# A change to a kernel

A Trainium2 kernel in raw Bass. Each change is traced through the code before it is run; then its result is given, and at the end why.

## The inputs

From the reference program:

~~~python
kernel_name = 'mk_prb_d2_jaxref_r4_85ad11'
~~~

The reference program's inputs, by name, type and shape:

~~~text
L0_attn_encodings: float32 [8, 1024, 256]
L0_attn_attn_W: float32 [256, 768]
L0_attn_attn_b: float32 [768]
L0_attn_out_W: float32 [256, 256]
L0_attn_out_b: float32 [256]
L0_ffn_router_w: float32 [256, 8]
L0_ffn_router_b: float32 [8]
L0_ffn_expert_w: float32 [8, 256, 256]
L0_ffn_expert_b: float32 [8, 256]
L1_attn_W1: float32 [512, 256]
L1_attn_b1: float32 [512]
L1_attn_W2: float32 [256, 512]
L1_attn_b2: float32 [256]
L1_attn_Wq: float32 [256, 256]
L1_attn_Wk: float32 [256, 256]
L1_attn_Wv: float32 [256, 256]
L1_attn_Wo: float32 [256, 256]
L1_ffn_W_exp: float32 [256, 1024]
L1_ffn_b_exp: float32 [1024]
L1_ffn_up_weights: float32 [10, 512, 2, 2]
L1_ffn_up_bias: float32 [1024]
L1_ffn_down_weights: float32 [10, 512, 2, 2]
L1_ffn_W_con: float32 [1024, 256]
L1_ffn_b_con: float32 [256]
L1_ffn_down_bias: float32 [256]
~~~

## The kernel

This version passes the check below. Parts that the changes do not touch are left out, as marked.

~~~python
from contextlib import ExitStack
import numpy as np
import concourse.bass as bass
from concourse import mybir
F32 = mybir.dt.float32
BF16 = mybir.dt.bfloat16
ALU = mybir.AluOpType
ACT = mybir.ActivationFunctionType
AX = mybir.AxisListType.X
P = 128
NB, T, D = 8, 1024, 256
H, HS = 16, 16
QH = 4
NQ = H // QH
TT = T // P
KC = D // P
NE = 8
FH = 1024
HT = FH // P
MH = 2 * D
MT = MH // P
STAGES = 10
HALF = 512
BLK = HS
Q_ORDER = (0, 0, 1, 0, 2, 1)
K_ORDER = (0, 1, 0, 2, 0, 1)
SROWS = BLK * len(Q_ORDER)
MROWS = 3
SCALE = HS ** -0.5
NEG = -1.0e30
BIG = 3.0e38
VC = HS + 1
LN_EPS = 1e-5
EPS = 1e-6
class Counter:
    def __init__(self, sem):
        self.sem, self.n = sem, 0
    def add(self, by):
        self.n += by
        return self, self.n
class Lane:
    def __init__(self, name, counter):
        self.name, self.counter, self.queue, self.known = name, counter, [], {}
    def wait(self, *marks):
        for m in marks:
            if m is None:
                continue
            counter, value = m
            if self.known.get(id(counter), 0) < value:
                self.known[id(counter)] = value
                self.queue.append(lambda eng, s=counter.sem, v=value: eng.wait_ge(s, v))
    def do(self, fn, *marks, done=None, by=1, signal=True):
        self.wait(*marks)
        if not signal:
            self.queue.append(lambda eng: fn(eng))
            return None
        counter = done or self.counter
        mark = counter.add(by)
        self.queue.append(lambda eng, s=counter.sem: fn(eng).then_inc(s, by))
        return mark
    def run(self, eng):
        for step in self.queue:
            step(eng)
def two_layers(nc, ctx, a, out):
    def sb(name, shape, dt=F32):
        return ctx.enter_context(nc.sbuf_tensor(name, shape, dt))
    def bank(name):
        return ctx.enter_context(nc.psum_tensor(name, [P, HALF], F32))
    def sem(name):
        return Counter(ctx.enter_context(nc.semaphore(name)))
    pe = Lane("pe", sem("pe_done"))
    act = Lane("act", sem("act_done"))
    dve = Lane("dve", sem("dve_done"))
    pool = Lane("pool", sem("pool_done"))
    sp = Lane("sp", None)
    pe_scores, pe_max = sem("pe_scores"), sem("pe_max")
    act_exp, dve_max = sem("act_exp"), sem("dve_max")
    weights_in = sem("weights_in")
    def load(dst, src, counter, *marks):
        return sp.do(lambda e: e.dma_start(dst, src), *marks, done=counter, by=16)
    max_bank = [bank("max0"), bank("max1")]
    score_bank = [bank("score0"), bank("score1")]
    pv_bank = [bank("pv0"), bank("pv1")]
    chain_bank, bulk_bank = bank("chain"), bank("bulk")
    max_free, score_free, pv_free = [None, None], [None, None], [None, None]
# ... lines 86 to 109 left out
    normT = sb("normT", [P, KC, T])
# ... lines 111 to 123 left out
    rstd = sb("rstd", [P, TT])
    recip = sb("recip", [P, 4, QH])
    logit = sb("logit", [P, TT, NE])
    lwork = sb("lwork", [P, TT, NE])
    lmax, lsum = sb("lmax", [P, TT]), sb("lsum", [P, TT])
    gate_w = [sb(f"gate_w{i}", [P, TT, NE]) for i in range(2)]
    gateT = sb("gateT", [NE, T])
    x1_dram = nc.dram_tensor("x1_scratch", [NB, P, TT, D], F32, kind="Internal").ap()
    bf_w = metric[:, :, :].rearrange("p a b -> p (a b)").rearrange("p (c j) -> p c j", c=4)
    bf_t = hid[:, :].rearrange("p (c j) -> p c j", c=4)
    bias_row, dbias = normT[0:1, 0, :], normT[0:1, 1, 0:D]
    def bcast(ap, n, p=P):
        return ap.rearrange("(o n) -> o n", o=1).to_broadcast((p, n))
    W = {}
    def weight(name, dst, src):
        W[name] = load(dst, src, weights_in)
# ... lines 140 to 181 left out
    one = pool.do(lambda e: e.memset(ones_row[:], 1.0), causal_ready)
    pool.wait(one)
    consts.append(pool.do(lambda e: e.memset(power[:, 0, :], -0.5)))
    consts.append(pool.do(lambda e: e.memset(power[:, 1, :], 0.5)))
    for n in range(NE):
        consts.append(pool.do(lambda e, n=n: e.memset(first_wins[:, :, n:n + 1], float(NE - n))))
# ... lines 188 to 190 left out
        consts.append(pool.do(lambda e, i=i: e.memset(values[i][:, :, :, HS:VC], 1.0)))
# ... lines 192 to 196 left out
    pv_free = [pv_clear, pv_clear]
    blocks = [(0, 0), (0, 1)]
# ... lines 199 to 201 left out
    NBL = len(blocks)
    NP_ = NBL * NQ
    srcT_ready, values_ready, normT_ready, metric_ready = {}, {}, {}, {}
# ... lines 205 to 210 left out
    state = {"parts_read": None, "rest_read": None, "gated_read": None, "turned_read": None,
             "mpart": None, "hid_read": None, "normT_read": None, "metric_read": [None, None],
             "x1": {}, "ffn": None, "experts": [None, None], "gateT_read": None,
             "gate_read": [None, None], "recip": None, "metric_hold": None}
    expert_in = [sem("expert_in0"), sem("expert_in1")]
    heads_out = {}
    def mm(bk, lhsT, rhs, start, stop, *marks, done=False, counter=None):
        return pe.do(lambda e: e.matmul(bk, lhsT, rhs, start=start, stop=stop), *marks,
                     signal=done, done=counter)
    def small_op(lane, fn, *marks):
        return lane.do(fn, *marks)
    def transpose_block(src, src_ready, dst, dst_free):
        last = None
# ... lines 224 to 237 left out
    def norm_job(bi):
        layer, b = blocks[bi]
# ... lines 240 to 264 left out
        S = lambda i: small[:, i, :]
# ... lines 266 to 308 left out
    def values_job(bi):
        layer, _ = blocks[bi]
        buf = bi % 2
        w = w0v if layer == 0 else w1v
        for t in range(0, TT, 2):
            for i in range(2):
                for c in range(KC):
                    m = mm(chain_bank[:, i * D:(i + 1) * D], srcT[buf][:, c, (t + i) * P:(t + i + 1) * P],
                           w[:, c, :], c == 0, c == KC - 1, free["chain"], srcT_ready[bi], all_weights,
                           done=(i == 1 and c == KC - 1))
            yield True
            view = values[buf][:, t:t + 2, :, 0:HS]
            src = chain_bank[:].rearrange("p (t h d) -> p t h d", t=2, h=H)
            if layer == 0:
                last = dve.do(lambda e, view=view, src=src: e.tensor_tensor(
                    view, src, b0v[:].rearrange("p (o h d) -> p o h d", o=1, h=H).to_broadcast((P, 2, H, HS)), ALU.add),
                    m, values_read[buf], ready, all_weights)
            else:
                last = act.do(lambda e, view=view, src=src: e.copy(view, src), m, values_read[buf], ready)
            free["chain"] = last
            yield False
        values_ready[bi] = last
        srcT_read[buf] = m
    def router_job(bi):
        buf = bi % 2
        G = gate_w[buf]
        for t in range(TT):
            for c in range(KC):
                m = mm(chain_bank[:, t * NE:(t + 1) * NE], srcT[buf][:, c, t * P:(t + 1) * P], rw[:, c, :],
                       c == 0, c == KC - 1, free["chain"], srcT_ready[bi], all_weights,
                       done=(t == TT - 1 and c == KC - 1))
        srcT_read[buf] = m
        yield True
        rb_all = rb[:].rearrange("p (o n) -> p o n", o=1).to_broadcast((P, TT, NE))
        lg = dve.do(lambda e: e.tensor_tensor(logit[:], chain_bank[:, 0:TT * NE].rearrange(
            "p (t n) -> p t n", t=TT), rb_all, ALU.add), m, all_weights)
        free["chain"] = lg
        yield False
        mx = dve.do(lambda e: e.tensor_reduce(lmax[:], logit[:], AX, ALU.max), lg)
        bc = lambda v: v[:].rearrange("p (t o) -> p t o", o=1).to_broadcast((P, TT, NE))
        sh = dve.do(lambda e: e.tensor_tensor(lwork[:], logit[:], bc(lmax), ALU.subtract), mx)
        ex = act.do(lambda e: e.activation(logit[:], lwork[:], ACT.Exp), sh)
        eq = dve.do(lambda e: e.tensor_scalar(lwork[:], lwork[:], 0.0, None, ALU.is_equal), ex)
        eq = dve.do(lambda e: e.tensor_tensor(lwork[:], lwork[:], first_wins[:], ALU.mult), eq, ready)
        fm = dve.do(lambda e: e.tensor_reduce(lmax[:], lwork[:], AX, ALU.max), eq)
        yield False
        oh = dve.do(lambda e: e.tensor_tensor(lwork[:], lwork[:], bc(lmax), ALU.is_equal), fm)
        sm = dve.do(lambda e: e.tensor_reduce(lsum[:], logit[:], AX, ALU.add), ex)
        sm = dve.do(lambda e: e.reciprocal(lsum[:], lsum[:]), sm)
        gw = dve.do(lambda e: e.tensor_tensor(G[:], lwork[:], bc(lsum), ALU.mult), oh, sm, state["gate_read"][buf])
        state["gate_ready", bi] = gw
        yield False
    def experts_job(bi):
        buf = bi % 2
        for ex in range(NE):
            s = ex % 2
            win = load(w_expert[s][:], a["expert_w"][ex], expert_in[s], state["experts"][s])
            for t in range(0, TT, 2):
                for i in range(2):
                    for c in range(KC):
                        m = mm(bulk_bank[:, i * D:(i + 1) * D], srcT[buf][:, c, (t + i) * P:(t + i + 1) * P],
                               w_expert[s][:, c, :], c == 0, c == KC - 1, free["bulk"], win,
                               srcT_ready[bi], done=(i == 1 and c == KC - 1))
                state["experts"][s] = m
                yield True
                for i in range(2):
                    key = ("moe", bi, t + i)
                    last = dve.do(lambda e, i=i, t=t, ex=ex: e.scalar_tensor_tensor(
                        out=acc[buf][:, t + i, :], in0=bulk_bank[:, i * D:(i + 1) * D],
                        scalar=gate_w[buf][:, t + i, ex:ex + 1], in1=acc[buf][:, t + i, :],
                        op0=ALU.mult, op1=ALU.add), m, state["gate_ready", bi], state.get(key))
                    state[key] = last
                free["bulk"] = last
                yield False
        srcT_read[buf] = m
        acc_ready[bi] = last
    def quad_job(n):
        bi, quad = divmod(n, NQ)
        layer, _ = blocks[bi]
# ... lines 388 to 391 left out
        for half in range(2):
            cols = slice(half * HALF, (half + 1) * HALF)
            for c in range(KC):
                m = mm(chain_bank[:], w[:, c, quad, :], srcT[buf][:, c, cols], c == 0, c == KC - 1,
                       free["chain"], srcT_ready[bi], all_weights, done=(c == KC - 1))
            yield True
            if layer == 0:
                bias = b0qk[:, quad:quad + 1]
                hi = act.do(lambda e, cols=cols, bias=bias: e.activation(
                    part[0][:, cols], chain_bank[:], ACT.Identity, bias=bias), m, state["parts_read"], all_weights)
                r = dve.do(lambda e, cols=cols, bias=bias: e.scalar_tensor_tensor(
# ... lines 403 to 405 left out
            else:
# ... lines 407 to 410 left out
                state["metric_read"][quad // 2] = a1
                pe.wait(a1)
                free["chain"] = a2
                hi = dve.do(lambda e, cols=cols: e.tensor_copy(part[0][:, cols], gated[:]), a1, a2, state["parts_read"])
# ... lines 415 to 431 left out
    def metric_job(bi):
        hidden = hid[:].rearrange("p (m n) -> p m n", m=MT)
        for half in range(2):
            cols = slice(half * HALF, (half + 1) * HALF)
            for mt in range(MT):
                for c in range(KC):
                    m = mm(bulk_bank[:], wm1[:, c, mt * P:(mt + 1) * P], normT[:, c, cols], c == 0, c == KC - 1,
                           free["bulk"], normT_ready[bi], all_weights, done=(c == KC - 1))
                yield True
                th = act.do(lambda e, mt=mt: e.activation(hidden[:, mt, :], bulk_bank[:], ACT.Tanh,
                                                          bias=bm1[:, mt:mt + 1]), m, state["hid_read"], state["bm1_ready"])
                free["bulk"] = th
                yield False
            for pair in range(2):
                for kt in range(MT):
                    m = mm(bulk_bank[:], wm2[:, kt, pair, :], hidden[:, kt, :], kt == 0, kt == MT - 1,
                           free["bulk"], th, done=(kt == MT - 1))
                yield True
                g = metric[:, pair, cols]
                t2 = act.do(lambda e, g=g, pair=pair: e.activation(g, bulk_bank[:], ACT.Tanh, bias=bm2[:, pair:pair + 1]),
                            m, state["metric_read"][pair], state["metric_hold"])
                free["bulk"] = t2
                metric_ready[bi, pair] = dve.do(lambda e, g=g, pair=pair: e.tensor_scalar(
                    g, g, 0.1, eta[:, pair:pair + 1], ALU.mult, ALU.add), t2, ready)
                yield False
            state["hid_read"] = m
        state["normT_read"] = m
    def ffn_job(bi, quarters):
        buf = bi % 2
        Q = T // 4
        hidden = hid[:].rearrange("p (h n) -> p h n", h=HT)
        for q in quarters:
            cols = slice(q * Q, (q + 1) * Q)
            for ht in range(0, HT, 2):
                for i in range(2):
                    for c in range(KC):
                        m = mm(bulk_bank[:, i * Q:(i + 1) * Q], wexp[:, c, (ht + i) * P:(ht + i + 1) * P],
                               normT[:, c, cols], c == 0, c == KC - 1, free["bulk"], normT_ready[bi],
                               state["ffn_ready"], state["ffn_ready2"], done=(i == 1 and c == KC - 1))
                yield True
                ev = dve.do(lambda e, ht=ht: e.tensor_tensor(
                    hidden[:, ht:ht + 2, :], bulk_bank[:].rearrange("p (h n) -> p h n", h=2),
                    bexp[:, ht:ht + 2].rearrange("p (h o) -> p h o", o=1).to_broadcast((P, 2, Q)), ALU.add),
                    m, state["hid_read"], state["ffn_bias"])
                free["bulk"] = ev
                yield False
            state["normT_read"] = m
            ge = act.do(lambda e: e.activation(hid[:], hid[:], ACT.Gelu), ev)
            yield False
            for i in range(2):
                for ht in range(HT):
                    m = mm(bulk_bank[:, i * D:(i + 1) * D], hidden[:, ht, i * P:(i + 1) * P], wcon[:, ht, :],
                           ht == 0, False, free["bulk"], ge)
                m = mm(bulk_bank[:, i * D:(i + 1) * D], ones_row[:], bcon[:], False, True, state["bcon_ready"],
                       ready, done=(i == 1))
            state["hid_read"] = m
            yield True
            view = acc[buf][:, 2 * q:2 * q + 2, :]
            last = dve.do(lambda e, view=view: e.tensor_tensor(view, bulk_bank[:].rearrange("p (t d) -> p t d", t=2),
                                                               view, ALU.add), m, acc_loaded[bi])
            free["bulk"] = last
            yield False
        acc_ready[bi] = last
    def butterfly_job():
        bw_in = sem("butterfly_in")
        temp = [None]
        done = all_weights
        wread = None
        for stage in range(STAGES):
# ... lines 501 to 508 left out
        for ht in range(HT):
            m = pe.do(lambda e, ht=ht: e.transpose(chain_bank[:, ht:ht + 1], bias_row[0:1, ht * P:(ht + 1) * P],
                                                   ident[0:1, 0:1]), free["chain"], state["ffn_ready"],
                      signal=(ht == HT - 1))
        yield True
        state["ffn_bias"] = dve.do(lambda e: e.tensor_tensor(bexp[:], chain_bank[:, 0:HT], upb[:], ALU.add), m, all_weights)
        free["chain"] = state["ffn_bias"]
        state["bcon_ready"] = dve.do(lambda e: e.tensor_tensor(bcon[:], bcon[:], dbias, ALU.add), all_weights)
        wt_in = sem("wcon_in")
        held = [normT[:, i, :] for i in range(KC)]
        for i in range(KC):
            dn = load(held[i], a["wconT"][i * P:(i + 1) * P, :], wt_in, m, state["bcon_ready"])
        done_t = dn
        for stage in reversed(range(STAGES)):
# ... lines 523 to 533 left out
                        held[tile][:, (ht + i) * P:(ht + i + 1) * P], ident[:]), free["chain"], done_t, dn, id_ready,
# ... lines 535 to 545 left out
    def butterfly_stage(p, y, s, order, win, ydone, wread):
# ... lines 547 to 556 left out
        return r, r
    def load_job(bi):
        layer, b = blocks[bi]
        buf = bi % 2
        src = x_dram[b] if layer == 0 else x1_dram[b]
        acc_loaded[bi] = load(acc[buf][:], src, x_in[buf], state.get(("stored", buf)),
                              state["x1"].get(b) if layer == 1 else None)
        yield False
    def finish_job(bi):
        layer, b = blocks[bi]
        buf = bi % 2
        O = tok[buf]
# ... lines 569 to 580 left out
        for t in range(0, TT, 2):
# ... lines 582 to 588 left out
            free["chain"] = ev
            yield True
            for i in range(2):
                for c in range(KC):
                    last = layer == 1 and c == KC - 1
                    m = mm(chain_bank[:, i * D:(i + 1) * D], turned[:, (2 * i + c) * P:(2 * i + c + 1) * P], w[:, c, :],
                           c == 0, last, ev, free["chain"], done=(last and i == 1))
                if layer == 0:
                    mm(chain_bank[:, i * D:(i + 1) * D], ones_row[:], b0o[:], False, False, ready)
                    m = mm(chain_bank[:, i * D:(i + 1) * D], gateT[:, (t + i) * P:(t + i + 1) * P], expert_b[:],
                           False, True, gates, done=(i == 1))
            state["turned_read"] = m
            yield True
            view = acc[buf][:, t:t + 2, :]
            pv = chain_bank[:].rearrange("p (t d) -> p t d", t=2)
# ... lines 604 to 625 left out
            yield False
        if layer == 0:
            state["gateT_read"] = m
        state[("stored", buf)] = store
        if layer == 0:
            state["x1"][b] = store
    zsum = sb("zsum", [P, 2])
    def heads_job(n, hq, bank_i, pv_mark, srt):
        bi, quad = divmod(n, NQ)
        O = tok[bi % 2]
        ev = act.do(lambda e: e.copy(turned[:], pv_bank[bank_i][:]), pv_mark, state["turned_read"])
        pv_free[bank_i] = ev
        for i in range(4):
            m = pe.do(lambda e, i=i: e.transpose(chain_bank[:, i * P:(i + 1) * P], turned[:, i * P:(i + 1) * P], ident[:]),
                      free["chain"], ev, signal=(i == 3))
        state["turned_read"] = m
        yield True
        bk = chain_bank[:].rearrange("p (t h r) -> p t h r", t=4, h=QH)
        rc = dve.do(lambda e: e.reciprocal(recip[:].rearrange("p t (h o) -> p t h o", o=1), bk[:, :, :, HS:HS + 1]),
                    m, state["recip"])
        dst = O[:, hq * 4:hq * 4 + 4, quad * 64:(quad + 1) * 64].rearrange("p t (h d) -> p t h d", h=QH)
        last = dve.do(lambda e: e.tensor_tensor(dst, bk[:, :, :, 0:HS], recip[:].rearrange(
            "p t (h o) -> p t h o", o=1).to_broadcast((P, 4, QH, HS)), ALU.mult), rc, tok_read[bi % 2])
        state["recip"] = last
        free["chain"] = last
        heads_out[bi] = last
        yield False
    def maxes_job(n):
        slot, mb = n % 3, n % 2
        M = maxes[mb]
        m = dve.do(lambda e: e.tensor_tensor(negmax[:].rearrange("p (h t) -> p h t", h=QH), M[:, 0, :, :],
                                             M[:, 1, :, :], ALU.min), (dve_max, dve_max.n), state.get("negmax_read"))
        maxes_read[mb] = m
        m = pe.do(lambda e: e.transpose(chain_bank[0:QH * TT, 0:P], negmax[:], ident[:]), m, free["chain"])
        state["negmax_read"] = m
        yield True
        mp = mpart[mb]
        src = chain_bank[0:QH * TT, 0:P]
        h = dve.do(lambda e: e.tensor_copy(mp[:, 0, :], src), m, state["mpart"])
        r = dve.do(lambda e: e.tensor_tensor(mrest[:], src, mp[:, 0, :], ALU.subtract), h)
        free["chain"] = r
        md = dve.do(lambda e: e.tensor_copy(mp[:, 1, :], mrest[:]), r)
        lo = dve.do(lambda e: e.tensor_tensor(mp[:, 2, :], mrest[:], mp[:, 1, :], ALU.subtract), md)
        for i in range(3):
            mark = load(qstack[slot][SROWS + i:SROWS + i + 1, :, :], mp[:, i, :], stackm_in[slot], lo, stack_read[slot])
        stackm_ready[n] = mark
        state["mpart"] = mark
        yield False
    def first_pass(n):
        bi, _ = divmod(n, NQ)
        layer, _ = blocks[bi]
        slot, M = n % 3, maxes[n % 2]
        pe.wait(k_ones)
        if layer == 0:
            dve.do(lambda e: e.memset(M[:, 1, :, 0:4], BIG), maxes_read[n % 2], done=dve_max)
        for j in range(QH):
            for t in range(TT):
                for half in range(2):
                    width = HALF
                    if layer == 0:
                        width = min(HALF, (t + 1) * P - half * HALF)
                        if width <= 0:
                            continue
                    i = first_pass.count % 2
                    first_pass.count += 1
                    bk = max_bank[i]
                    diag = layer == 0 and half == t // 4
                    m = mm(bk[:, 0:width], qstack[slot][0:SROWS, j, t * P:(t + 1) * P],
                           kstack[slot][0:SROWS, j, half * HALF:half * HALF + width], True, not diag,
                           stack_ready[n], max_free[i], done=not diag, counter=pe_max)
                    if diag:
                        m = mm(bk[:, width - P:width], ident_bf[:], causal[:], False, True, causal_ready,
                               done=True, counter=pe_max)
                    max_free[i] = dve.do(lambda e, bk=bk, width=width, half=half, j=j, t=t: e.tensor_reduce(
                        M[:, half, j, t:t + 1], bk[:, 0:width], AX, ALU.max, negate=True), m, maxes_read[n % 2],
                        done=dve_max)
                    yield
    first_pass.count = 0
    def second_pass(n):
        bi, quad = divmod(n, NQ)
        layer, _ = blocks[bi]
        slot, V = n % 3, values[bi % 2]
        pending = None
        def product(hq, kt, nk, c0, pb, masked):
            for j in range(QH):
                m = pe.do(lambda e, j=j: e.matmul(pv_bank[hq][32 * j:32 * j + VC, c0:HALF], V[:, kt, 4 * quad + j, :],
                                                  prob[pb][:, j, c0:HALF], start=(kt == 0), stop=(kt == nk - 1)),
                          masked, values_ready[bi], pv_free[hq] if kt == 0 else None, signal=(j == QH - 1))
            second_pass.read[pb] = m
            return m
        for hq in range(2):
            nk = TT if layer == 1 or hq == 1 else 4
            for kt in range(nk):
                c0 = max(0, kt * P - hq * HALF) if layer == 0 else 0
                pb = second_pass.count % 2
                second_pass.count += 1
                for j in range(QH):
                    i = j % 2
                    m = mm(score_bank[i][:, c0:HALF], kstack[slot][0:SROWS + MROWS, j, kt * P:(kt + 1) * P],
                           qstack[slot][0:SROWS + MROWS, j, hq * HALF + c0:(hq + 1) * HALF], True, True,
                           score_free[i], stack_ready[n], stackm_ready[n], done=True, counter=pe_scores)
                    e_ = act.do(lambda e, i=i, j=j, c0=c0, pb=pb: e.activation(prob[pb][:, j, c0:HALF],
                                score_bank[i][:, c0:HALF], ACT.Exp, scale=SCALE), m, second_pass.read[pb], done=act_exp)
                    score_free[i] = e_
                masked = e_
                if layer == 0 and kt * P >= hq * HALF:
                    view = prob[pb][:, :, c0:c0 + P]
                    masked = pool.do(lambda e, view=view: e.affine_select(
                        out=view, in_=view, compare_op=ALU.is_ge, fill=0.0, base=0,
                        pattern=[[0, QH], [1, P]], channel_multiplier=-1), e_)
                if pending:
                    product(*pending)
                pending = (hq, kt, nk, c0, pb, masked)
                if kt == nk - 1:
                    stack_read[slot] = (pe_scores, pe_scores.n)
                yield None
                if kt == nk - 1:
                    m = product(*pending)
                    pending = None
                    values_read[bi % 2] = m
                    yield ("out", n, hq, m)
    second_pass.count, second_pass.read = 0, [None, None]
    class Stream:
        def __init__(self):
            self.jobs, self.urgent, self.held, self.now = [], [], False, None
        def step(self):
            if self.now is None or (not self.held and self.urgent and not self.now[1]):
                if self.urgent:
                    if self.now is not None:
                        self.jobs.insert(0, self.now[0])
                    self.now = (self.urgent.pop(0), True)
                elif self.jobs:
                    self.now = (self.jobs.pop(0), False)
                else:
                    return False
            try:
                self.held = next(self.now[0])
            except StopIteration:
                self.now, self.held = None, False
            return True
        def empty(self):
            return self.now is None and not self.jobs and not self.urgent
        def drain(self):
            while not self.empty():
                self.step()
    chain, bulk = Stream(), Stream()
    def jobs_of(period):
        cj, bj, cs, bs = [], [], 0, 0
        bi, q = divmod(period, NQ)
        if q == 0 and bi >= 1:
            cj.append(finish_job(bi - 1)); cs += 20
            if bi + 1 < NBL and period > 0:
                cj.append(load_job(bi + 1))
        if 0 <= period + 2 < NP_:
            cj.append(quad_job(period + 2)); cs += 7
        nb = bi + 1
        if q == 1 and nb < NBL:
            cj.append(norm_job(nb)); cs += 20 if blocks[nb][0] == 0 else 50
            cj.append(values_job(nb)); cs += 10
            if blocks[nb][0] == 0:
                cj.append(router_job(nb)); cs += 8
        if nb < NBL and q in (2, 3):
            if blocks[nb][0] == 1 and q == 2:
                bj.append(ffn_job(nb, (0,))); bs += 12
            if blocks[nb][0] == 1 and q == 3:
                bj.append(ffn_job(nb, (1,))); bs += 12
        if q == 0 and blocks[bi][0] == 1:
            soon = bi + 1 < NBL and blocks[bi + 1][0] == 1
            bj.append(ffn_job(bi, (2, 3) if soon else (2,))); bs += 24 if soon else 12
        if q == 1 and blocks[bi][0] == 1 and not (bi + 1 < NBL and blocks[bi + 1][0] == 1):
            bj.append(ffn_job(bi, (3,))); bs += 12
        return cj, bj, cs, bs
    def run_all(*jobs):
        for g in jobs:
            for _ in g:
                pass
    run_all(norm_job(0), values_job(0), router_job(0), quad_job(0), quad_job(1))
    blk = load_job(1); run_all(blk)
    for _ in first_pass(0):
        pass
    run_all(maxes_job(0))
    experts = {bi: experts_job(bi) for bi in range(NBL) if blocks[bi][0] == 0}
    butter = butterfly_job()
    for period in range(NP_):
        bi, q = divmod(period, NQ)
        cj, bj, cs, bs = jobs_of(period)
        chain.jobs += cj
        nb = bi + 1
        if q == 1 and nb < NBL and blocks[nb][0] == 1:
            pass
        bulk.jobs += bj
        if q == 0 and blocks[bi][0] == 0 or (q == 1 and blocks[bi][0] == 0):
            pass
        ex_steps = 0
        ex_gen = None
        cand = nb if q in (2, 3) else bi
        if cand < NBL and blocks[cand][0] == 0 and cand in experts:
            ex_gen = experts[cand]
            left = (4 if q == 2 else 3 if q == 3 else 2 if q == 0 else 1)
            if cand == 0:
                left = 2 if q == 0 else 1
            ex_steps = {4: 16, 3: 16, 2: 16, 1: 200}[left] if cand else (32 if left == 2 else 200)
            bs += min(ex_steps, 32)
        atten = second_pass(period)
        first = first_pass(period + 1) if period + 1 < NP_ else iter(())
        layer = blocks[bi][0]
        n_steps = 16 if layer == 1 else 12
        next_layer = blocks[(period + 1) // NQ][0] if period + 1 < NP_ else 1
        n_first = (64 if next_layer == 1 else 48)
        done_first = done_c = done_b = 0
        k = 0
        bfly_left = 40 if butter is not None and period < 4 else 0
        for ev in atten:
            if ev is not None:
                chain.urgent.append(heads_job(ev[1], ev[2], ev[2], ev[3], None))
                continue
            k += 1
            frac = k / n_steps
            while done_first < n_first * frac:
                done_first += 1
                next(first, None)
                if done_first % 2:
                    continue
            while done_c < cs * frac:
                done_c += 1
                chain.step()
            while chain.urgent and not chain.held:
                chain.step()
            while done_b < bs * frac:
                done_b += 1
                if ex_gen is not None and ex_steps > 0:
                    ex_steps -= 1
                    if next(ex_gen, "end") == "end":
                        ex_gen = None
                elif not bulk.step():
                    break
            if butter is not None:
                for _ in range(3):
                    if chain.held:
                        break
                    held = next(butter, "end")
                    while held is True:
                        held = next(butter, "end")
                    if held == "end":
                        butter = None
                        break
        for _ in first:
            pass
        chain.drain()
        if period == NQ and butter is not None:
            run_all(butter)
            butter = None
        if ex_gen is not None:
            while ex_steps > 0 and next(ex_gen, "end") != "end":
                ex_steps -= 1
        bulk.drain()
        if q == 1 and nb < NBL and blocks[nb][0] == 1:
            run_all(metric_job(nb))
        if period + 1 < NP_:
            run_all(maxes_job(period + 1))
    run_all(finish_job(NBL - 1))
    for c in acc_out:
        sp.wait((c, c.n))
    with nc.Block() as block:
        block.sync(sp.run)
        block.tensor(pe.run)
        block.scalar(act.run)
        block.vector(dve.run)
        block.gpsimd(pool.run)
def build(nc, aps, out):
    with ExitStack() as ctx:
        two_layers(nc, ctx, aps, out)
def kernel(**inputs):
    import concourse.bacc as bacc
    from concourse.bass_utils import run_bass_kernel_spmd
    g = {k: np.asarray(v) for k, v in inputs.items()}
    def rows(w):
        return w.reshape(w.shape[0] // P, P, -1).transpose(1, 0, 2)
    def quad_cols(w):
        w = w.reshape(*w.shape[:-1], NQ, QH, HS)
        return np.swapaxes(w, -1, -2).reshape(*w.shape[:-3], NQ, QH * HS)
# ... lines 907 to 947 left out
    arrays, aps = {}, {}
    for name, v in host.items():
        v = np.ascontiguousarray(v)
        arrays["in_" + name] = v
        aps[name] = nc.dram_tensor("in_" + name, v.shape, mybir.dt.from_np(v.dtype), kind="ExternalInput").ap()
    out = nc.dram_tensor("out", (NB, T, D), F32, kind="ExternalOutput").ap()
# ... lines 954 to 957 left out
~~~

## The check

Each version is built for the chip and then run in the instruction-level simulator with its race detector on. The run must end, and the outputs must be finite and agree with the reference within bounds. A version can fail by a data race, a semaphore race, a deadlock, NaN or inf, wrong values, a read of memory that it has not written, or a refusal by the build. The simulator fills memory that was never written with NaN and refuses most reads of bytes that still belong to an earlier tile.

## Change 1, to the kernel above

~~~diff
--- before.py
+++ after.py
@@ -32,6 +32,8 @@
 VC = HS + 1
 LN_EPS = 1e-5
 EPS = 1e-6
+FIRST_AHEAD = 1.3
+BUTTER_RATE = 0.3
 class Counter:
     def __init__(self, sem):
         self.sem, self.n = sem, 0
@@ -39,8 +41,9 @@
         self.n += by
         return self, self.n
 class Lane:
-    def __init__(self, name, counter):
-        self.name, self.counter, self.queue, self.known = name, counter, [], {}
+    cost = 0.0
+    def __init__(self, name, counter, price):
+        self.name, self.counter, self.queue, self.known, self.price = name, counter, [], {}, price
     def wait(self, *marks):
         for m in marks:
             if m is None:
@@ -49,8 +52,9 @@
             if self.known.get(id(counter), 0) < value:
                 self.known[id(counter)] = value
                 self.queue.append(lambda eng, s=counter.sem, v=value: eng.wait_ge(s, v))
-    def do(self, fn, *marks, done=None, by=1, signal=True):
+    def do(self, fn, *marks, done=None, by=1, signal=True, price=None):
         self.wait(*marks)
+        Lane.cost += self.price if price is None else price
         if not signal:
             self.queue.append(lambda eng: fn(eng))
             return None
@@ -61,18 +65,26 @@
     def run(self, eng):
         for step in self.queue:
             step(eng)
-def two_layers(nc, ctx, a, out):
+class Memory:
+    def __init__(self, nc, ctx):
+        self.nc, self.ctx, self.held = nc, ctx, {}
+    def get(self, name, make):
+        if name not in self.held:
+            self.held[name] = make()
+        return self.held[name]
+def two_layers(mem, a, out, plan):
+    nc, ctx = mem.nc, mem.ctx
     def sb(name, shape, dt=F32):
-        return ctx.enter_context(nc.sbuf_tensor(name, shape, dt))
+        return mem.get(name, lambda: ctx.enter_context(nc.sbuf_tensor(name, shape, dt)))
     def bank(name):
-        return ctx.enter_context(nc.psum_tensor(name, [P, HALF], F32))
+        return mem.get(name, lambda: ctx.enter_context(nc.psum_tensor(name, [P, HALF], F32)))
     def sem(name):
-        return Counter(ctx.enter_context(nc.semaphore(name)))
-    pe = Lane("pe", sem("pe_done"))
-    act = Lane("act", sem("act_done"))
-    dve = Lane("dve", sem("dve_done"))
-    pool = Lane("pool", sem("pool_done"))
-    sp = Lane("sp", None)
+        return Counter(mem.get(name, lambda: ctx.enter_context(nc.semaphore(name))))
+    pe = Lane("pe", sem("pe_done"), 60)
+    act = Lane("act", sem("act_done"), 100)
+    dve = Lane("dve", sem("dve_done"), 100)
+    pool = Lane("pool", sem("pool_done"), 100)
+    sp = Lane("sp", None, 20)
     pe_scores, pe_max = sem("pe_scores"), sem("pe_max")
     act_exp, dve_max = sem("act_exp"), sem("dve_max")
     weights_in = sem("weights_in")
@@ -128,7 +140,7 @@
     lmax, lsum = sb("lmax", [P, TT]), sb("lsum", [P, TT])
     gate_w = [sb(f"gate_w{i}", [P, TT, NE]) for i in range(2)]
     gateT = sb("gateT", [NE, T])
-    x1_dram = nc.dram_tensor("x1_scratch", [NB, P, TT, D], F32, kind="Internal").ap()
+    x1_dram = mem.get("x1", lambda: nc.dram_tensor("x1_scratch", [NB, P, TT, D], F32, kind="Internal").ap())
     bf_w = metric[:, :, :].rearrange("p a b -> p (a b)").rearrange("p (c j) -> p c j", c=4)
     bf_t = hid[:, :].rearrange("p (c j) -> p c j", c=4)
     bias_row, dbias = normT[0:1, 0, :], normT[0:1, 1, 0:D]
@@ -215,8 +227,11 @@
     expert_in = [sem("expert_in0"), sem("expert_in1")]
     heads_out = {}
     def mm(bk, lhsT, rhs, start, stop, *marks, done=False, counter=None):
+        n = 1
+        for size in rhs.shape[1:]:
+            n *= size
         return pe.do(lambda e: e.matmul(bk, lhsT, rhs, start=start, stop=stop), *marks,
-                     signal=done, done=counter)
+                     signal=done, done=counter, price=n * (4 if rhs.dtype == F32 else 1) / 2.4)
     def small_op(lane, fn, *marks):
         return lane.do(fn, *marks)
     def transpose_block(src, src_ready, dst, dst_free):
@@ -316,7 +331,7 @@
                     m = mm(chain_bank[:, i * D:(i + 1) * D], srcT[buf][:, c, (t + i) * P:(t + i + 1) * P],
                            w[:, c, :], c == 0, c == KC - 1, free["chain"], srcT_ready[bi], all_weights,
                            done=(i == 1 and c == KC - 1))
-            yield True
+                    yield True
             view = values[buf][:, t:t + 2, :, 0:HS]
             src = chain_bank[:].rearrange("p (t h d) -> p t h d", t=2, h=H)
             if layer == 0:
@@ -358,9 +373,9 @@
         gw = dve.do(lambda e: e.tensor_tensor(G[:], lwork[:], bc(lsum), ALU.mult), oh, sm, state["gate_read"][buf])
         state["gate_ready", bi] = gw
         yield False
-    def experts_job(bi):
+    def experts_job(bi, quarter):
         buf = bi % 2
-        for ex in range(NE):
+        for ex in range(2 * quarter, 2 * quarter + 2):
             s = ex % 2
             win = load(w_expert[s][:], a["expert_w"][ex], expert_in[s], state["experts"][s])
             for t in range(0, TT, 2):
@@ -369,8 +384,8 @@
                         m = mm(bulk_bank[:, i * D:(i + 1) * D], srcT[buf][:, c, (t + i) * P:(t + i + 1) * P],
                                w_expert[s][:, c, :], c == 0, c == KC - 1, free["bulk"], win,
                                srcT_ready[bi], done=(i == 1 and c == KC - 1))
+                        yield True
                 state["experts"][s] = m
-                yield True
                 for i in range(2):
                     key = ("moe", bi, t + i)
                     last = dve.do(lambda e, i=i, t=t, ex=ex: e.scalar_tensor_tensor(
@@ -394,7 +409,7 @@
             for c in range(KC):
                 m = mm(chain_bank[:], w[:, c, quad, :], srcT[buf][:, c, cols], c == 0, c == KC - 1,
                        free["chain"], srcT_ready[bi], all_weights, done=(c == KC - 1))
-            yield True
+                yield True
             if layer == 0:
                 bias = b0qk[:, quad:quad + 1]
                 hi = act.do(lambda e, cols=cols, bias=bias: e.activation(
@@ -437,7 +452,7 @@
                 for c in range(KC):
                     m = mm(bulk_bank[:], wm1[:, c, mt * P:(mt + 1) * P], normT[:, c, cols], c == 0, c == KC - 1,
                            free["bulk"], normT_ready[bi], all_weights, done=(c == KC - 1))
-                yield True
+                    yield True
                 th = act.do(lambda e, mt=mt: e.activation(hidden[:, mt, :], bulk_bank[:], ACT.Tanh,
                                                           bias=bm1[:, mt:mt + 1]), m, state["hid_read"], state["bm1_ready"])
                 free["bulk"] = th
@@ -446,7 +461,7 @@
                 for kt in range(MT):
                     m = mm(bulk_bank[:], wm2[:, kt, pair, :], hidden[:, kt, :], kt == 0, kt == MT - 1,
                            free["bulk"], th, done=(kt == MT - 1))
-                yield True
+                    yield True
                 g = metric[:, pair, cols]
                 t2 = act.do(lambda e, g=g, pair=pair: e.activation(g, bulk_bank[:], ACT.Tanh, bias=bm2[:, pair:pair + 1]),
                             m, state["metric_read"][pair], state["metric_hold"])
@@ -468,7 +483,7 @@
                         m = mm(bulk_bank[:, i * Q:(i + 1) * Q], wexp[:, c, (ht + i) * P:(ht + i + 1) * P],
                                normT[:, c, cols], c == 0, c == KC - 1, free["bulk"], normT_ready[bi],
                                state["ffn_ready"], state["ffn_ready2"], done=(i == 1 and c == KC - 1))
-                yield True
+                        yield True
                 ev = dve.do(lambda e, ht=ht: e.tensor_tensor(
                     hidden[:, ht:ht + 2, :], bulk_bank[:].rearrange("p (h n) -> p h n", h=2),
                     bexp[:, ht:ht + 2].rearrange("p (h o) -> p h o", o=1).to_broadcast((P, 2, Q)), ALU.add),
@@ -482,6 +497,7 @@
                 for ht in range(HT):
                     m = mm(bulk_bank[:, i * D:(i + 1) * D], hidden[:, ht, i * P:(i + 1) * P], wcon[:, ht, :],
                            ht == 0, False, free["bulk"], ge)
+                    yield True
                 m = mm(bulk_bank[:, i * D:(i + 1) * D], ones_row[:], bcon[:], False, True, state["bcon_ready"],
                        ready, done=(i == 1))
             state["hid_read"] = m
@@ -492,8 +508,9 @@
             free["bulk"] = last
             yield False
         acc_ready[bi] = last
+    butterfly_in, wcon_in = sem("butterfly_in"), sem("wcon_in")
     def butterfly_job():
-        bw_in = sem("butterfly_in")
+        bw_in = butterfly_in
         temp = [None]
         done = all_weights
         wread = None
@@ -514,7 +531,7 @@
         state["ffn_bias"] = dve.do(lambda e: e.tensor_tensor(bexp[:], chain_bank[:, 0:HT], upb[:], ALU.add), m, all_weights)
         free["chain"] = state["ffn_bias"]
         state["bcon_ready"] = dve.do(lambda e: e.tensor_tensor(bcon[:], bcon[:], dbias, ALU.add), all_weights)
-        wt_in = sem("wcon_in")
+        wt_in = wcon_in
         held = [normT[:, i, :] for i in range(KC)]
         for i in range(KC):
             dn = load(held[i], a["wconT"][i * P:(i + 1) * P, :], wt_in, m, state["bcon_ready"])
@@ -593,6 +610,7 @@
                     last = layer == 1 and c == KC - 1
                     m = mm(chain_bank[:, i * D:(i + 1) * D], turned[:, (2 * i + c) * P:(2 * i + c + 1) * P], w[:, c, :],
                            c == 0, last, ev, free["chain"], done=(last and i == 1))
+                    yield True
                 if layer == 0:
                     mm(chain_bank[:, i * D:(i + 1) * D], ones_row[:], b0o[:], False, False, ready)
                     m = mm(chain_bank[:, i * D:(i + 1) * D], gateT[:, (t + i) * P:(t + i + 1) * P], expert_b[:],
@@ -630,7 +648,7 @@
         if layer == 0:
             state["x1"][b] = store
     zsum = sb("zsum", [P, 2])
-    def heads_job(n, hq, bank_i, pv_mark, srt):
+    def heads_job(n, hq, bank_i, pv_mark):
         bi, quad = divmod(n, NQ)
         O = tok[bi % 2]
         ev = act.do(lambda e: e.copy(turned[:], pv_bank[bank_i][:]), pv_mark, state["turned_read"])
@@ -710,7 +728,7 @@
             for j in range(QH):
                 m = pe.do(lambda e, j=j: e.matmul(pv_bank[hq][32 * j:32 * j + VC, c0:HALF], V[:, kt, 4 * quad + j, :],
                                                   prob[pb][:, j, c0:HALF], start=(kt == 0), stop=(kt == nk - 1)),
-                          masked, values_ready[bi], pv_free[hq] if kt == 0 else None, signal=(j == QH - 1))
+                          masked, values_ready[bi], pv_free[hq] if kt == 0 else None, signal=(j == QH - 1), price=180)
             second_pass.read[pb] = m
             return m
         for hq in range(2):
@@ -727,14 +745,18 @@
                     e_ = act.do(lambda e, i=i, j=j, c0=c0, pb=pb: e.activation(prob[pb][:, j, c0:HALF],
                                 score_bank[i][:, c0:HALF], ACT.Exp, scale=SCALE), m, second_pass.read[pb], done=act_exp)
                     score_free[i] = e_
+                    if j == 1 and pending:
+                        product(*pending)
+                        pending = None
+                        yield None
+                    if j < QH - 1:
+                        yield None
                 masked = e_
                 if layer == 0 and kt * P >= hq * HALF:
                     view = prob[pb][:, :, c0:c0 + P]
                     masked = pool.do(lambda e, view=view: e.affine_select(
                         out=view, in_=view, compare_op=ALU.is_ge, fill=0.0, base=0,
                         pattern=[[0, QH], [1, P]], channel_multiplier=-1), e_)
-                if pending:
-                    product(*pending)
                 pending = (hq, kt, nk, c0, pb, masked)
                 if kt == nk - 1:
                     stack_read[slot] = (pe_scores, pe_scores.n)
@@ -769,132 +791,117 @@
             while not self.empty():
                 self.step()
     chain, bulk = Stream(), Stream()
+    butter_credit = [0.0]
     def jobs_of(period):
-        cj, bj, cs, bs = [], [], 0, 0
         bi, q = divmod(period, NQ)
+        cj, bj = [], []
         if q == 0 and bi >= 1:
-            cj.append(finish_job(bi - 1)); cs += 20
-            if bi + 1 < NBL and period > 0:
+            cj.append(finish_job(bi - 1))
+            if bi + 1 < NBL:
                 cj.append(load_job(bi + 1))
-        if 0 <= period + 2 < NP_:
-            cj.append(quad_job(period + 2)); cs += 7
+        if period + 2 < NP_:
+            cj.append(quad_job(period + 2))
         nb = bi + 1
+        if q == 0 and nb < NBL:
+            cj.append(norm_job(nb))
         if q == 1 and nb < NBL:
-            cj.append(norm_job(nb)); cs += 20 if blocks[nb][0] == 0 else 50
-            cj.append(values_job(nb)); cs += 10
+            cj.append(values_job(nb))
             if blocks[nb][0] == 0:
-                cj.append(router_job(nb)); cs += 8
-        if nb < NBL and q in (2, 3):
-            if blocks[nb][0] == 1 and q == 2:
-                bj.append(ffn_job(nb, (0,))); bs += 12
-            if blocks[nb][0] == 1 and q == 3:
-                bj.append(ffn_job(nb, (1,))); bs += 12
-        if q == 0 and blocks[bi][0] == 1:
-            soon = bi + 1 < NBL and blocks[bi + 1][0] == 1
-            bj.append(ffn_job(bi, (2, 3) if soon else (2,))); bs += 24 if soon else 12
-        if q == 1 and blocks[bi][0] == 1 and not (bi + 1 < NBL and blocks[bi + 1][0] == 1):
-            bj.append(ffn_job(bi, (3,))); bs += 12
-        return cj, bj, cs, bs
+                cj.append(router_job(nb))
+        two_in_a_row = nb < NBL and blocks[bi][0] == 1 and blocks[nb][0] == 1
+        if q in (2, 3) and nb < NBL:
+            bj.append(ffn_job(nb, (q - 2,)) if blocks[nb][0] == 1 else experts_job(nb, q - 2))
+        if q == 0:
+            bj.append(ffn_job(bi, (2, 3) if two_in_a_row else (2,)) if blocks[bi][0] == 1 else experts_job(bi, 2))
+        if q == 1 and not two_in_a_row:
+            bj.append(ffn_job(bi, (3,)) if blocks[bi][0] == 1 else experts_job(bi, 3))
+        if q == 1 and nb < NBL and blocks[nb][0] == 1 and not two_in_a_row:
+            bj.append(metric_job(nb))
+        return cj, bj, two_in_a_row
     def run_all(*jobs):
         for g in jobs:
             for _ in g:
                 pass
-    run_all(norm_job(0), values_job(0), router_job(0), quad_job(0), quad_job(1))
-    blk = load_job(1); run_all(blk)
-    for _ in first_pass(0):
-        pass
-    run_all(maxes_job(0))
-    experts = {bi: experts_job(bi) for bi in range(NBL) if blocks[bi][0] == 0}
-    butter = butterfly_job()
+    run_all(norm_job(0), values_job(0), router_job(0), quad_job(0), quad_job(1), load_job(1), first_pass(0),
+            maxes_job(0))
+    butter = [butterfly_job()]
+    did = {}
+    bulk.jobs += [experts_job(0, 0), experts_job(0, 1)]
     for period in range(NP_):
         bi, q = divmod(period, NQ)
-        cj, bj, cs, bs = jobs_of(period)
+        cj, bj, two_in_a_row = jobs_of(period)
         chain.jobs += cj
-        nb = bi + 1
-        if q == 1 and nb < NBL and blocks[nb][0] == 1:
-            pass
         bulk.jobs += bj
-        if q == 0 and blocks[bi][0] == 0 or (q == 1 and blocks[bi][0] == 0):
-            pass
-        ex_steps = 0
-        ex_gen = None
-        cand = nb if q in (2, 3) else bi
-        if cand < NBL and blocks[cand][0] == 0 and cand in experts:
-            ex_gen = experts[cand]
-            left = (4 if q == 2 else 3 if q == 3 else 2 if q == 0 else 1)
-            if cand == 0:
-                left = 2 if q == 0 else 1
-            ex_steps = {4: 16, 3: 16, 2: 16, 1: 200}[left] if cand else (32 if left == 2 else 200)
-            bs += min(ex_steps, 32)
         atten = second_pass(period)
         first = first_pass(period + 1) if period + 1 < NP_ else iter(())
-        layer = blocks[bi][0]
-        n_steps = 16 if layer == 1 else 12
-        next_layer = blocks[(period + 1) // NQ][0] if period + 1 < NP_ else 1
-        n_first = (64 if next_layer == 1 else 48)
-        done_first = done_c = done_b = 0
-        k = 0
-        bfly_left = 40 if butter is not None and period < 4 else 0
-        for ev in atten:
+        def step_second():
+            ev = next(atten, "end")
+            if ev == "end":
+                return False
             if ev is not None:
-                chain.urgent.append(heads_job(ev[1], ev[2], ev[2], ev[3], None))
-                continue
-            k += 1
-            frac = k / n_steps
-            while done_first < n_first * frac:
-                done_first += 1
-                next(first, None)
-                if done_first % 2:
-                    continue
-            while done_c < cs * frac:
-                done_c += 1
+                chain.urgent.append(heads_job(ev[1], ev[2], ev[2], ev[3]))
+            return True
+        def step_first():
+            if next(first, "end") == "end":
+                if period + 1 < NP_:
+                    chain.urgent.append(maxes_job(period + 1))
+                return False
+            return True
+        def step_butterfly():
+            if not butter or chain.held:
+                return bool(butter)
+            held = next(butter[0], "end")
+            while held is True:
+                held = next(butter[0], "end")
+            if held == "end":
+                butter.clear()
+                return False
+            return True
+        steps = {"second": step_second, "first": step_first, "chain": chain.step, "bulk": bulk.step}
+        ahead = {"second": 1.0, "first": FIRST_AHEAD, "chain": 1.1, "bulk": 1.0}
+        live, work = dict(steps), dict.fromkeys(steps, 0.0)
+        while live:
+            def progress(s):
+                return work[s] / (plan.get((period, s), 1.0) * 1.0 + 1e-9) / ahead[s]
+            s = min(live, key=progress)
+            if s == "second" and chain.urgent and not chain.held:
+                s = "chain"
+            before = Lane.cost
+            fn = steps[s]
+            if not fn():
+                if s in live:
+                    del live[s]
+            work[s] += max(Lane.cost - before, 1.0)
+            if period <= NQ and butter:
+                butter_credit[0] += BUTTER_RATE
+                while butter_credit[0] > 1 and step_butterfly():
+                    butter_credit[0] -= 1
+        for s in steps:
+            did[period, s] = work[s]
+        chain.drain()
+        bulk.drain()
+        if period == NQ - 1 and butter:
+            while chain.held:
                 chain.step()
-            while chain.urgent and not chain.held:
-                chain.step()
-            while done_b < bs * frac:
-                done_b += 1
-                if ex_gen is not None and ex_steps > 0:
-                    ex_steps -= 1
-                    if next(ex_gen, "end") == "end":
-                        ex_gen = None
-                elif not bulk.step():
-                    break
-            if butter is not None:
-                for _ in range(3):
-                    if chain.held:
-                        break
-                    held = next(butter, "end")
-                    while held is True:
-                        held = next(butter, "end")
-                    if held == "end":
-                        butter = None
-                        break
-        for _ in first:
-            pass
-        chain.drain()
-        if period == NQ and butter is not None:
-            run_all(butter)
-            butter = None
-        if ex_gen is not None:
-            while ex_steps > 0 and next(ex_gen, "end") != "end":
-                ex_steps -= 1
-        bulk.drain()
-        if q == 1 and nb < NBL and blocks[nb][0] == 1:
-            run_all(metric_job(nb))
-        if period + 1 < NP_:
-            run_all(maxes_job(period + 1))
+            run_all(butter.pop())
+        if q == 1 and two_in_a_row:
+            run_all(metric_job(bi + 1))
     run_all(finish_job(NBL - 1))
     for c in acc_out:
         sp.wait((c, c.n))
-    with nc.Block() as block:
-        block.sync(sp.run)
-        block.tensor(pe.run)
-        block.scalar(act.run)
-        block.vector(dve.run)
-        block.gpsimd(pool.run)
+    return did, (sp, pe, act, dve, pool)
 def build(nc, aps, out):
     with ExitStack() as ctx:
-        two_layers(nc, ctx, aps, out)
+        mem = Memory(nc, ctx)
+        plan, _ = two_layers(mem, aps, out, {})
+        plan, _ = two_layers(mem, aps, out, plan)
+        _, (sp, pe, act, dve, pool) = two_layers(mem, aps, out, plan)
+        with nc.Block() as block:
+            block.sync(sp.run)
+            block.tensor(pe.run)
+            block.scalar(act.run)
+            block.vector(dve.run)
+            block.gpsimd(pool.run)
 def kernel(**inputs):
     import concourse.bacc as bacc
     from concourse.bass_utils import run_bass_kernel_spmd
~~~

### Trace

1. Diff inventory.
   - Constants `FIRST_AHEAD`, `BUTTER_RATE`; `Lane` gains a price. `Memory` caches tensors, banks and semaphores by name. `two_layers` returns its lanes, and `build` calls it three times.
   - `mm` prices matmuls by `rhs` size and dtype.
   - Extra `yield True` inside the matmul loops of values, experts, quad, metric, ffn and finish (`chain_bank`, `bulk_bank`).
   - `experts_job` is split in quarters (`w_expert`, `expert_in`, `acc`, `gate_w`).
   - The butterfly semaphores move out of the generator. `heads_job` loses an argument.
   - `second_pass` emits the pending product after j == 1 of the next key tile (`prob`, `pv_bank`).
   - `jobs_of`: `norm_job` moves from q == 1 to q == 0, and `metric_job` enters the bulk stream at q == 1 except for two layer-1 blocks in a row. `maxes_job` becomes urgent chain work. The butterfly is finished after period 3.

2. Three builds. Does the third reuse stale counters or emit twice? `Counter(mem.get(...))` makes a fresh counter with n = 0 around the same semaphore, and `Lane.queue` is fresh each time. Only the last set of lanes goes to `block.sync(sp.run)` and the others, so semaphore values start at zero once. Names in the left-out lines cannot be compared. Closed for the printed names.

3. Deadlock. Every wait uses a mark returned by an earlier `do`, hence a signal already queued. Generation order is therefore a valid order of all lanes, whatever the scheduler picks, and no cycle can form. The counterpart risk is a reader generated after the writer that should follow it; the steps below look for that.

4. Held yields. Could another job use `chain_bank` during an open accumulation? `Stream.step` switches to urgent only if `not self.held`, and `step_butterfly` returns when `chain.held`. The new `yield True` lines are all held. In `finish_job` the b0o and gateT matmuls follow in the same held region. Only bulk jobs among the printed lines use `bulk_bank`, one at a time. The accumulation groups stay whole.

5. `second_pass`. At kt = 0, pb = 0 and nothing is pending. At kt = 1, pb = 1: j = 0 and 1 write `prob[1]`, then `product` reads `prob[0]` and sets `read[0]`. At kt = 2, pb = 0: the exp waits `second_pass.read[0]`, which now exists. At kt = nk-1 the last product is emitted after `yield None`, and pending is cleared before hq = 1. Parameters kt, c0 and pb are bound by the call to `product`. `masked` is the j = 3 exp or the pool select of that tile. No stale probability tile remains.

6. `experts_job`. Quarter 0 takes ex 0, 1; quarter 3 takes 6, 7. s is 0, 1 in each, and `state["experts"][s]` carries the previous last matmul across quarters, so a reload of `w_expert[s]` waits. Block 0 runs all four quarters by period 1. Block 1 takes periods 2 and 3, then 4 and 5. `finish_job(1)` comes in period 8. The `("moe", bi, t)` marks persist. Consistent.

7. `maxes_job` as urgent. It is queued when `first_pass(period + 1)` is exhausted, so `(dve_max, dve_max.n)` covers all maxima. If chain has left `live`, `chain.drain()` still runs it before period + 1. It writes qstack slot (period+1) % 3, whose earlier full reader, `second_pass(period-2)`, has already set `stack_read`. Closed.

8. Butterfly against `normT`, `hid`, `metric`. It ends at period 3 by `run_all(butter.pop())`. The first layer-1 norm can come at period 4 (block 2), and metric at period 5. Generation order holds.

9. `norm_job` at q == 0: what does it write, and who still reads that? `srcT[nb % 2]` was last read by block bi-1, whose quad jobs and expert quarters were generated by period 4(bi-1)+1. `load_job(nb)` precedes it in the chain list. That buffer is clear.
   `normT` is one tensor, `sb("normT", [P, KC, T])`, with no buffer index. `metric_job` and `ffn_job` both read it behind `normT_ready[bi]`, so a layer-1 norm refreshes it for its block.

10. Can two layer-1 blocks be neighbours? `blocks` starts with `(0, 0), (0, 1)`. If all 8 batches pass both layers, six layer-0 blocks remain, while keeping eight layer-1 blocks apart needs seven separators. At least one neighbouring pair exists, and the code provides `two_in_a_row` for it. Take bi = 14, nb = 15 as the likely pair, period 56.

11. Period 56 by hand. Chain: `finish_job(13)`, `load_job(15)`, `quad_job(58)`, `norm_job(15)`. Bulk: `ffn_job(14, (2, 3))`. Before the change the norm stood at q == 1, period 57, after `bulk.drain()` of period 56, so all ffn reads of block 14's `normT` were generated first. Now both advance in `while live` by `progress`, chain 1.1 ahead. Nothing printed holds back the norm's `normT` writes until quarter 3 has been expanded.
    `state["normT_read"] = m` is set once per quarter, after its expansion matmuls. A norm write generated while quarter 3 is pending can wait only on quarter 2's mark. The later quarter-3 matmuls, reading `normT[:, c, 768:1024]`, wait on `normT_ready[14]` and `free["bulk"]`, neither naming block 15's write. They then either race with the evacuation into `normT` or read block 15's rows.

12. Does the interleaving decide it? Quarter 3 starts near half of the bulk work and its expansion ends near 70 percent. Finish and quad come first in chain, so the norm fills roughly its second half, which overlaps. Whether columns 768 to 1023 are written before that point depends on `norm_job` and `transpose_block`, partly left out; ascending token order would put them late and could escape. The ordering is left to the price estimates, not to a wait.

13. `metric_job(15)`, the other shared-buffer case, stays at the end of period 57 through `run_all`, after the quad jobs reading `metric` for block 14. For other pairs it follows `experts_job(bi, 3)` in bulk, and `norm_job(nb)` was drained one period before. Closed.

14. Weighing. Streams, products, expert quarters and semaphores hold. The one open fault is `normT`: `norm_job(15)` moved beside `ffn_job(14, (2, 3))` with no mark for reads not yet generated. If a `normT` write falls before the quarter-3 matmuls in generation, the first report is expected to be a data race between the PE read and the evacuation write, with wrong values behind it. A pass would need the unseen norm to write the last columns late enough. The forecast leans to a race, with real doubt.

Verdict before the run: it fails with a data race (chance of passing: 42 in 100).

### Result

The version failed with a data race.

~~~text
RaceCondition: Single-core race (core 0)
WRITE(normT) without proper synchronization with prior op READ(normT) which is PE instruction #14784, but this WRITE is only synchronized with PE instructions through #14782.
Prior Instruction I-24284 :  PE Matmult out=[dt.float32@bulk_set+256:[[512, 128], [1, 256]]] in=[dt.float32@normT_set+1792:[[2048, 128], [1, 256]], dt.float32@wexp_set+1920:[[2048, 128], [1, 128]]] start_tensor_calc=False stop_tensor_calc=True tile_size=(128, 128) tile_position=(0, 0)  update:S[pe_done]++1
Current Instruction I-34778 : ACT TensorCopy wait:S[pe_done]>=1838 out=[dt.float32@normT_set+768:[[2048, 128], [128, 2], [1024, 2], [1, 128]]] in=[dt.float32@chain_set:[[512, 128], [1, 512]]]  update:S[act_done]++1
~~~

## Trying a fix

Step 11 found it: the prior `normT` read at `normT_set+1792`, `wexp_set+1920` is c = 1, ht + i = 7 of quarter 3. The ACT write at `normT_set+768` fills columns 768 to 1023 and is ordered only through PE #14782, short of #14784.

~~~diff
--- before.py
+++ after.py
@@ -803,5 +803,6 @@
             cj.append(quad_job(period + 2))
         nb = bi + 1
-        if q == 0 and nb < NBL:
+        two_in_a_row = nb < NBL and blocks[bi][0] == 1 and blocks[nb][0] == 1
+        if q == (1 if two_in_a_row else 0) and nb < NBL:
             cj.append(norm_job(nb))
         if q == 1 and nb < NBL:
@@ -809,5 +810,4 @@
             if blocks[nb][0] == 0:
                 cj.append(router_job(nb))
-        two_in_a_row = nb < NBL and blocks[bi][0] == 1 and blocks[nb][0] == 1
         if q in (2, 3) and nb < NBL:
             bj.append(ffn_job(nb, (q - 2,)) if blocks[nb][0] == 1 else experts_job(nb, q - 2))
~~~

For two layer-1 neighbours the norm returns to q == 1. `bulk.drain()` at q == 0 has then generated both ffn quarters, so `state["normT_read"]` names quarter 3's last matmul. The norm still precedes `values_job` and the `run_all` of `metric_job`; every other pair keeps the early norm. No tensor or semaphore is added. The remaining risk is a later fault hidden by this race, or a left-out line in `norm_job`; a pass is likelier. Chance of passing: 85 in 100.

The patched version passed the check.

The run confirms the cause and the forecast; the patched version was not run on a chip. The patch cures the fault and gives up only the early norm beside `ffn_job(bi, (2, 3))`. In the forecast, `state["normT_read"]` "names quarter 3's last matmul" is false: it names the last expansion matmul, since the matmuls with `wcon` and `bcon` follow. That the norm waits on that mark rests on left-out lines.

## Why change 1 failed

A write must be ordered after every earlier read of the bytes that it replaces. A writer can wait only on a mark that exists when it is generated, and `ffn_job` sets `state["normT_read"] = m` after a quarter's expansion. Before the change, `bulk.drain()` closed the period ahead of the norm's.

The fault is not only the simulator's: the Trainium skill's architecture overview calls unsynchronised access by independent engines a real hazard.

The trace in hindsight. The forecast was right. Step 11 decided it: quarter 3's reads of `normT[:, c, 768:1024]` against the moved norm's write. It is false in "can wait only on quarter 2's mark": the reported copy reads `chain_bank`, so it must also wait for the PE's writes there, and its wait for `pe_done` at 1838 reaches PE #14782, past quarter 2's last expansion matmul. Quarter 3's reads queued on the PE before #14782 were therefore ordered; the reported read, #14784, was queued after it.

Step 3 is false in "Every wait uses a mark returned by an earlier `do`": `(dve_max, dve_max.n)` and `(pe_scores, pe_scores.n)` are built from counters by hand. Their increments were already queued, so its conclusion stands.

Step 10 took the pair 14 and 15 as likely without the left-out `blocks` lines, and the message does not confirm that pair. Step 12 rested on the left-out lines of `norm_job` and `transpose_block`. Its thought that the late columns "could escape" is settled: the write to them did not.

To carry over. When a job that overwrites a tensor is moved beside a job that still reads it, and the streams interleave, check that every read of the bytes to be replaced is generated before the write, and that the write is ordered after each of those reads, by a mark or by the order of a queue that it waits on.
